# A change to a kernel

A Trainium2 kernel in raw Bass. Each change is traced through the code before it is run; then its result is given, and at the end why.

## The inputs

From the reference program:

~~~python
kernel_name = 'mk_adaln_d1_jaxref_r8_610ca8'
~~~

The reference program's inputs, by name, type and shape:

~~~text
L0_attn_hidden_states: float32 [1, 1024, 512]
L0_attn_scales_q: float32 [4, 4096]
L0_attn_scales_k: float32 [4, 1024]
L0_attn_scales_v: float32 [4, 1024]
L0_attn_scales_o: float32 [32, 512]
L0_attn_qw_q: int32 [512, 4096]
L0_attn_qw_k: int32 [512, 1024]
L0_attn_qw_v: int32 [512, 1024]
L0_attn_qw_o: int32 [4096, 512]
L0_ffn_W_gate: float16 [1792, 512]
L0_ffn_W_up: float16 [1792, 512]
L0_ffn_W_down: float16 [512, 1792]
L0_c: float32 [1, 512]
L0_wmod: float32 [512, 3072]
~~~

## The kernel

This version passes the check below. Parts that the changes do not touch are left out, as marked.

~~~python
from contextlib import ExitStack
from concourse import mybir
ALU = mybir.AluOpType
ACT = mybir.ActivationFunctionType
AX = mybir.AxisListType
F32 = mybir.dt.float32
F32R = mybir.dt.float32r
BF16 = mybir.dt.bfloat16
F16 = mybir.dt.float16
I32 = mybir.dt.int32
P = 128
S, H = 1024, 512
NH, NKV, HD = 32, 8, 128
HPG = NH // NKV
M = 1792
KT = H // P
ST = S // P
QB = 512
NB = S // QB
TPB = QB // P
UNITS = NB * HPG
TILES = UNITS * TPB
JOBS = 2 + 2 * HPG
JWK, JWV, JWQ, JWO = 0, 1, 2, 2 + HPG
SCALE = float(HD) ** -0.5
EPS = 1e-5
ZERO = 8.0
MT = M // P
NSMALL = 256
def f32(ap):
    return ap.bitcast(F32)
class Allocator:
    def __init__(self, nc, ctx):
        self.nc, self.ctx = nc, ctx
    def sbuf(self, name, shape, dt=F32):
        return self.ctx.enter_context(self.nc.sbuf_tensor(name, shape, dt))
    def sbuf_shared(self, name, shape, shared_shape=None):
        with self.nc.sbuf_tensor(name + "_place", shared_shape or shape, F32) as place:
            pass
        return self.sbuf(name, shape, F32R), place
    def psum(self, name, shape, dt=F32):
        return self.ctx.enter_context(self.nc.psum_tensor(name, shape, dt))
    def sem(self, name):
        return self.ctx.enter_context(self.nc.semaphore(name))
class Normalise:
    def __init__(self, al, tag, x, xn, z, shift, scale1, ident, hT_hi, hT_lo):
        self.x, self.xn, self.z, self.shift, self.scale1 = x, xn, z, shift, scale1
        self.ident, self.hT_hi, self.hT_lo = ident, hT_hi, hT_lo
        (self.stats_done, self.aggr_done, self.var_done, self.std_done, self.rstd_done, self.xn_done, self.turned,
         self.modulated, self.hi_done, self.lo_done) = (
            al.sem(tag + n) for n in ("stats_done", "aggr_done", "var_done", "std_done", "rstd_done", "xn_done",
                                      "turned", "modulated", "hi_done", "lo_done"))
    def use(self, banks, columns=None):
        self.banks = banks
        if columns is not None:
            self.stats, self.mv, self.var, self.std, self.rstd, self.fix = columns
    def tokens_dve(self, dve, b):
# ... lines 58 to 78 left out
        for i in tiles:
            dve.tensor_scalar(self.xn[:, i, :], x[:, i, :], mv[:, i, 0:1], rstd[:, i:i + 1],
                              ALU.subtract, ALU.mult).then_inc(self.xn_done, 1)
    def root_act(self, act, b):
        half = slice(b * TPB, (b + 1) * TPB)
        act.wait_ge(self.var_done, b + 1)
        act.activation(self.std[:, half], self.var[:, half], ACT.Sqrt).then_inc(self.std_done, 1)
    def piece_pe(self, pe, n):
        b, kt = n // KT, n % KT
        if kt == 0:
            pe.wait_ge(self.xn_done, (b + 1) * TPB)
        banks = len(self.banks)
        if n >= banks:
            pe.wait_ge(self.modulated, n - banks + 1)
        for t in range(TPB):
            mm = pe.transpose(self.banks[n % banks][:, t * P:(t + 1) * P],
                              self.xn[:, b * TPB + t, kt * P:(kt + 1) * P], self.ident[:, :])
        mm.then_inc(self.turned, 1)
    def piece_act(self, act, n):
        b, kt = n // KT, n % KT
        act.wait_ge(self.turned, n + 1)
        if n >= 2:
            act.wait_ge(self.lo_done, n - 1)
        act.activation(self.z[:, n % 2, :], self.banks[n % len(self.banks)], ACT.Identity,
                       bias=self.shift[:, kt:kt + 1], scale=self.scale1[:, kt:kt + 1]).then_inc(self.modulated, 1)
        act.wait_ge(self.modulated, n + 1)
        act.copy(self.hT_hi[:, kt, b * QB:(b + 1) * QB], self.z[:, n % 2, :]).then_inc(self.hi_done, 1)
    def piece_lo(self, eng, n):
        b, kt = n // KT, n % KT
        c = slice(b * QB, (b + 1) * QB)
        eng.wait_ge(self.hi_done, n + 1)
        eng.tensor_tensor(self.hT_lo[:, kt, c], self.z[:, n % 2, :], f32(self.hT_hi[:, kt, c]),
                          ALU.subtract).then_inc(self.lo_done, 1)
def chunks_of(n):
    b, t = n // (HPG * TPB), n % TPB
    first = n if b == 0 else HPG * TPB + 2 * (n - HPG * TPB)
    width = b * TPB + t + 1
    return [(first + k, TPB * k, min(TPB, width - TPB * k)) for k in range(b + 1)]
CHUNKS = HPG * TPB * 3
def attention_phase(nc, hT_hi, hT_lo, acc, ident, masks, kT_hi, kT_lo, pT_hi, pT_lo, x, z2, norm2, gates, mod_cols, raw,
                    raw_loaded, ffn_dram, x_dram, wmod_dram, c_dram,
                    wjobs, sjobs, cos_dram, sin_dram, ident_dram, masks_dram, r_scratch):
    identb, maskb = masks[:, 0, :], masks[:, 1, :]
    ctx = ExitStack()
    with ctx:
        al = Allocator(nc, ctx)
        sbuf, psum, sem = al.sbuf, al.psum, al.sem
        cosT, sinT = sbuf("cosT", [P, S]), sbuf("sinT", [P, S])
        v_hi, v_lo = sbuf("v_hi", [P, ST, HD], F32R), sbuf("v_lo", [P, ST, HD], F32R)
        kv_parts = [al.sbuf_shared(n, [P, KT, HD], [P, H]) for n in ("wk_hi", "wk_lo", "wv_hi", "wv_lo")]
        q_parts = [[al.sbuf_shared(f"wq_{n}{h}", [P, KT, HD], [P, H]) for n in ("hi", "lo")] for h in range(HPG)]
        (wk_hi, wk_lo, wv_hi, wv_lo), kv_places = [x[0] for x in kv_parts], [x[1] for x in kv_parts]
        wq_hi, wq_lo = [x[0][0] for x in q_parts], [x[1][0] for x in q_parts]
# ... lines 132 to 144 left out
        r_spread = z2
# ... lines 146 to 148 left out
        row_recip = sbuf("row_recip", [P, 2, TPB])
        ps = psum("ps", [P, 8, 512])
        SCORES = [ps[:, 0:2, :].rearrange("p a n -> p (a n)"), ps[:, 2:4, :].rearrange("p a n -> p (a n)")]
        TURN, CTX, PROJ = [ps[:, 4, :], ps[:, 5, :]], ps[:, 6, :], ps[:, 7, :]
# ... lines 153 to 159 left out
        norm = Normalise(al, "n1_", x, xn, z, mod1[:, 0:KT], mod1[:, KT:2 * KT], ident, hT_hi, hT_lo)
        norm.use(TURN, columns)
        norm2.use(TURN, columns)
        MOD2 = [(2, kv_places, roped_k[:, 0, :]),
                (5, kv_places, roped_k[:, 1, :]),
                (3, q_places[0], w_scale[:, 0, :]),
                (4, q_places[1], w_scale[:, 1, :])]
        MOD2_LOAD, MOD2_SUM = (0, 3, 4, 5), (2, 4, 6, 7)
        c_loaded, consts_loaded, wmod_loaded = sem("c_loaded"), sem("consts_loaded"), sem("wmod_loaded")
        x_loaded = [sem(f"x_loaded{b}") for b in range(NB)]
        silu_done, ones_ready = sem("silu_done"), sem("ones_ready")
        mod1_sums, mod1_ready, mod1_copied = sem("mod1_sums"), sem("mod1_ready"), sem("mod1_copied")
        mod2_loaded, mod2_sums, mod2_ready, mod2_steps = (
            sem(n) for n in ("mod2_loaded", "mod2_sums", "mod2_ready", "mod2_steps"))
        x_again = [sem(f"x_again{b}") for b in range(NB)]
        gate_ready, gate_copied = sem("gate_ready"), sem("gate_copied")
        residual_scaled = [sem("residual_scaled_pool"), sem("residual_scaled_dve")]
        residual_added = [sem(f"residual_added{b}") for b in range(NB)]
        tables_loaded = sem("tables_loaded")
        w_loaded = [sem("w_loaded0"), sem("w_loaded1")]
        w_dequant, w_hi_done, w_lo_done = sem("w_dequant"), sem("w_hi_done"), sem("w_lo_done")
        k_proj, k_swapped, k_cos, k_sin, k_roped, k_hi_done, k_lo_done = (
            sem(n) for n in ("k_proj", "k_swapped", "k_cos", "k_sin", "k_roped", "k_hi_done", "k_lo_done"))
        v_proj, v_copied, v_turned, v_hi_done, v_lo_done = (
            sem(n) for n in ("v_proj", "v_copied", "v_turned", "v_hi_done", "v_lo_done"))
        q_proj, q_swapped, q_cos, q_sin, q_roped, q_hi_done, q_lo_done = (
            sem(n) for n in ("q_proj", "q_swapped", "q_cos", "q_sin", "q_roped", "q_hi_done", "q_lo_done"))
        scores_ready, min_ready, probs_ready = sem("scores_ready"), sem("min_ready"), sem("probs_ready")
        turn_ready, turn_hi, turn_lo = sem("turn_ready"), sem("turn_hi"), sem("turn_lo")
        recip_ready, r_stored, r_loaded = sem("recip_ready"), sem("r_stored"), sem("r_loaded")
        ctx_ready, ctx_scaled, ctx_hi_done, ctx_lo_done = (
            sem(n) for n in ("ctx_ready", "ctx_scaled", "ctx_hi_done", "ctx_lo_done"))
        out_ready, out_added = sem("out_ready"), sem("out_added")
        block = ctx.enter_context(nc.Block())
        PV_AT = (0, 2)
        OUT_AT = HPG + 1
        OUT_SLOTS = ((0, 1), (0, 2), (1, 0), (1, 1))
        def over_groups(body):
            for g in range(NKV):
                body(g, g == 0, g == NKV - 1)
        JOBS_IN = ([], [], [JWO], [JWO + 1, JWO + 2], [JWO + 3, JWQ], [JWK, JWQ + 1], [JWV, JWQ + 2], [JWQ + 3])
        AHEAD = JWO
        def jobs_in(g, u, last):
            before = sum(len(x) for x in JOBS_IN[:u])
            jobs = []
            for i, k in enumerate(JOBS_IN[u]):
                if k >= JWO:
                    jobs.append((g, k, AHEAD + g * JOBS + before + i, (before + i) % 2))
                elif not last:
                    jobs.append((g + 1, k, AHEAD + g * JOBS + before + i, (before + i) % 2))
            return jobs
        def all_jobs(g, last):
            return [j for u in range(UNITS) for j in jobs_in(g, u, last)]
        def out_tile(g, u, t, first):
            if u == 0:
                return None if first else (1, t, g * ST - TPB + t, CTX)
            if (u - OUT_AT, t) in OUT_SLOTS:
                i = OUT_SLOTS.index((u - OUT_AT, t))
                return 0, i, g * ST + i, PROJ
            return None
        def q_quarters(u, t, last):
            if last and u + 2 >= UNITS:
                return []
            if u == OUT_AT:
                return {3: [0, 1, 2, 3]}.get(t, [])
            if u == OUT_AT + 1:
                return {2: [0, 1], 3: [2, 3]}.get(t, [])
            return {1: [0, 1], 2: [2], 3: [3]}.get(t, [])
        def ctx_split_slot(u):
            return (u + 2, 2) if u == HPG else (u + 2, 0)
        def w_parts(k):
            if k == JWK:
                hi, lo = wk_hi, wk_lo
            elif k == JWV:
                hi, lo = wv_hi, wv_lo
            elif k < JWO:
                hi, lo = wq_hi[k - JWQ], wq_lo[k - JWQ]
            else:
                return wo_hi[k - JWO][:, :], wo_lo[k - JWO][:, :]
            return hi[:, :, :].rearrange("p t n -> p (t n)"), lo[:, :, :].rearrange("p t n -> p (t n)")
        def turned_parts(n, j0, nj):
            b, t = n // (HPG * TPB), n % TPB
            at = j0 + TPB * (1 - b)
            return pT_hi[:, at:at + nj, t * P:(t + 1) * P], pT_lo[:, at:at + nj, t * P:(t + 1) * P]
        def chunk(bank, nj):
            return TURN[bank][:, 0:nj * P].rearrange("p (j q) -> p j q", q=P)
        KEYS, VALUES = [ps[:, 0, :], ps[:, 1, :]], [ps[:, 2, :], ps[:, 3, :]]
        GATE_ROWS = [PROJ, TURN[1]]
        VTURN = ps[:, 4:6, :].rearrange("p a n -> p (a n)")
        def gate_tile(eng, i, scaled):
            eng.tensor_tensor(acc[:, i, :], acc[:, i, :], gates[:, 0, :], ALU.mult).then_inc(scaled, 1)
        def add_x(eng, i, scaled, count, done):
            eng.wait_ge(scaled, count)
            eng.tensor_tensor(acc[:, i, :], acc[:, i, :], x[:, i, :], ALU.add).then_inc(done, 1)
        @block.sync
        def _(sp):
            def load_job(g, k, slot):
                sp.dma_start(w_int[:, slot, :], wjobs[g, k]).then_inc(w_loaded[slot], 16)
                sp.dma_start(w_scale[:, slot, :], sjobs[g, k].partition_broadcast(P)).then_inc(w_loaded[slot], 16)
            def spread_recip(g, u):
                sp.wait_ge(recip_ready, g * UNITS + u + 1)
                sp.dma_start(r_scratch[u % 2].rearrange("(t p) -> p t", p=P), row_recip[:, u % 2, :],
                             allow_slow_non_contiguous=True).then_inc(r_stored, 16)
                sp.wait_ge(r_stored, (g * UNITS + u + 1) * 16)
                sp.dma_start(r_spread[:, u % 2, :], r_scratch[u % 2].partition_broadcast(P)).then_inc(r_loaded, 16)
            def load_x(b, loaded):
                sp.dma_start(x[:, b * TPB:(b + 1) * TPB, :],
                             x_dram[b * QB:(b + 1) * QB, :].rearrange("(t p) n -> p t n", p=P)).then_inc(loaded[b], 16)
            def load_mod2(j):
                col, places, _ = MOD2[j]
                for kt in range(KT):
                    sp.dma_start(places[kt][:, :], wmod_dram[kt * P:(kt + 1) * P, col * H:(col + 1) * H])\
                        .then_inc(mod2_loaded, 16)
            sp.dma_start(c_col[:, :], c_dram).then_inc(c_loaded, 16)
            load_x(0, x_loaded)
            for j, w in enumerate((w_shift, w_scale1)):
                sp.dma_start(w[:, :, :], wmod_dram[:, j * H:(j + 1) * H].rearrange("(t p) n -> p t n", p=P))\
                    .then_inc(wmod_loaded, 16)
            sp.dma_start(ident[:, :], ident_dram).then_inc(consts_loaded, 16)
            sp.dma_start(masks[:, :, :], masks_dram).then_inc(consts_loaded, 16)
            load_job(0, 0, 0)
            load_x(1, x_loaded)
            for k in range(1, AHEAD):
                if k >= 2:
                    sp.wait_ge(w_dequant, k - 1)
                load_job(0, k, k % 2)
                if k == 1:
                    sp.dma_start(cosT[:, :], cos_dram).then_inc(tables_loaded, 16)
                    sp.dma_start(sinT[:, :], sin_dram).then_inc(tables_loaded, 16)
            for g, k, number, slot in all_jobs(0, False)[:2]:
                sp.wait_ge(w_dequant, number - 1)
                load_job(g, k, slot)
            def body(g, first, last):
                jobs = [(x[0], x[1]) for x in all_jobs(g, last)[2:]]
                if not last:
                    jobs += [(g + 1, JWO), (g + 1, JWO + 1)]
                for u in range(UNITS):
                    for _, _, number, slot in jobs_in(g, u, last):
                        if jobs:
                            sp.wait_ge(w_dequant, number + 1)
                            load_job(*jobs.pop(0), slot)
                    spread_recip(g, u)
                    if last and u in MOD2_LOAD:
                        j = MOD2_LOAD.index(u)
                        if j == 0:
                            sp.wait_ge(v_proj, NKV * NB)
                        elif j == 1:
                            sp.wait_ge(mod2_sums, KT)
                        else:
                            sp.wait_ge(q_proj, g * UNITS + HPG + 2 * (j - 1))
                        load_mod2(j)
                if last:
                    sp.wait_ge(ctx_ready, NKV * UNITS)
                    for b in range(NB):
                        load_x(b, x_again)
                    for s in range(2):
                        sp.dma_start(raw[:, s, :], ffn_dram[s]).then_inc(raw_loaded[s], 16)
            for g in range(NKV):
                body(g, g == 0, g == NKV - 1)
        @block.gpsimd
        def _(pool):
            pool.memset(ones[:, :], 1.0).then_inc(ones_ready, 1)
            def w_lo(number, k, slot):
                hi, lo = w_parts(k)
                pool.wait_ge(w_hi_done, number + 1)
                pool.tensor_tensor(lo, w_full[:, slot, :], f32(hi), ALU.subtract).then_inc(w_lo_done, 1)
            def q_add(unit):
                pool.wait_ge(q_sin, unit + 1)
                pool.tensor_tensor(roped[:, :], cosed, sined, ALU.add).then_inc(q_roped, 1)
            def ctx_lo_part(g, u):
                pool.wait_ge(ctx_hi_done, g * UNITS + u + 1)
                pool.tensor_tensor(ctx_lo[:, u % HPG, :], ctx_full[:, :], f32(ctx_hi[:, u % HPG, :]),
                                   ALU.subtract).then_inc(ctx_lo_done, 1)
            w_lo(0, 0, 0)
            for n in range(KT):
# ... lines 335 to 373 left out
        def _(act):
            def w_hi(number, k, slot):
                act.wait_ge(w_dequant, number + 1)
                act.copy(w_parts(k)[0], w_full[:, slot, :]).then_inc(w_hi_done, 1)
            def swap_halves(src):
                act.copy(swapped[0:64, :], src[64:128, :])
                return act.copy(swapped[64:128, :], src[0:64, :])
            def q_swap(unit, src):
                act.wait_ge(q_proj, unit + 1)
                swap_halves(src).then_inc(q_swapped, 1)
            def q_hi(unit, u):
                act.wait_ge(q_roped, unit + 1)
                act.copy(qT_hi[:, u % 2, :], roped[:, :]).then_inc(q_hi_done, 1)
            def turn(g, n):
                for c, j0, nj in chunks_of(n):
                    act.wait_ge(turn_ready, g * CHUNKS + c + 1)
                    act.copy(turned_parts(n, j0, nj)[0], chunk(c % 2, nj)).then_inc(turn_hi, 1)
            def ctx_hi_part(g, u):
                act.wait_ge(ctx_scaled, g * UNITS + u + 1)
                if u == HPG:
                    act.wait_ge(out_ready, g * ST + TPB)
                act.copy(ctx_hi[:, u % HPG, :], ctx_full[:, :]).then_inc(ctx_hi_done, 1)
            def k_swap(g, half):
                act.wait_ge(k_proj, g * NB + half + 1)
                if half:
                    act.wait_ge(k_sin, g * NB + half)
                swap_halves(KEYS[half]).then_inc(k_swapped, 1)
            def k_hi(g, half):
                act.wait_ge(k_roped, g * NB + half + 1)
                act.copy(kT_hi[:, half * QB:(half + 1) * QB], roped_k[:, half, :]).then_inc(k_hi_done, 1)
            def v_copy(g, half):
                act.wait_ge(v_proj, g * NB + half + 1)
                act.copy(vT[:, half * QB:(half + 1) * QB], VALUES[half]).then_inc(v_copied, 1)
            def v_hi_part(g):
                act.wait_ge(v_turned, g + 1)
                act.copy(v_hi[:, :, :].rearrange("p t d -> p (t d)"), VTURN).then_inc(v_hi_done, 1)
            act.wait_ge(c_loaded, 16)
            act.activation(c_silu[:, :], c_col[:, :], ACT.Silu).then_inc(silu_done, 1)
# ... lines 412 to 436 left out
            def body(g, first, last):
                for n in range(TILES):
                    u, t = n // TPB, n % TPB
                    width = (u // HPG * TPB + t + 1) * P
                    more = not (last and u == UNITS - 1)
                    if t == 0 and more:
                        q_swap(g * UNITS + u + 1, PROJ)
                    if n >= 2:
                        turn(g, n - 2)
                    act.wait_ge(min_ready, g * TILES + n + 1)
                    act.activation(probs[:, n % 2, 0:width], SCORES[n % 2][:, 0:width], ACT.Exp,
                                   bias=neg_max[:, n % 2:n % 2 + 1], scale=-1.0,
                                   accum_out=row_sum[:, u % 2, t:t + 1]).then_inc(probs_ready, 1)
                    if t == 1 and more:
                        q_hi(g * UNITS + u + 1, u + 1)
                    for w in range(UNITS):
                        if ctx_split_slot(w) == (u, t):
                            ctx_hi_part(g, w)
                    jobs = jobs_in(g, u, last)
                    if 2 <= t < 2 + len(jobs):
                        _, k, number, slot = jobs[t - 2]
                        w_hi(number, k, slot)
                ctx_hi_part(g, UNITS - 2)
                if not last:
                    k_swap(g + 1, 0)
                    k_swap(g + 1, 1)
                turn(g, TILES - 2)
                if not last:
                    k_hi(g + 1, 0)
                    v_copy(g + 1, 0)
                turn(g, TILES - 1)
                if not last:
                    k_hi(g + 1, 1)
                    v_copy(g + 1, 1)
                ctx_hi_part(g, UNITS - 1)
                if not last:
                    v_hi_part(g + 1)
                else:
                    for j in range(2):
                        act.wait_ge(gate_ready, j + 1)
                        act.copy(gates[:, j, :], GATE_ROWS[j]).then_inc(gate_copied, 1)
                    norm2.root_act(act, 0)
                    for n in range(KT):
# ... lines 480 to 483 left out
        def _(dve):
            def dequant(g, k, number, slot, count):
                dve.wait_ge(w_loaded[slot], count * 32)
                if not (isinstance(number, int) and number < 2):
                    dve.wait_ge(w_lo_done, number - 1)
                dve.scalar_tensor_tensor(out=w_full[:, slot, :], in0=w_int[:, slot, :], scalar=-ZERO,
                                         in1=w_scale[:, slot, :], op0=ALU.add, op1=ALU.mult).then_inc(w_dequant, 1)
            def q_rope(unit, u, src, first=False):
                c = slice(u // HPG * QB, (u // HPG + 1) * QB)
                dve.wait_ge(q_swapped, unit + 1)
                if not first:
                    dve.wait_ge(q_roped, unit)
                dve.scalar_tensor_tensor(out=cosed, in0=src, scalar=-SCALE, in1=cosT[:, c],
                                         op0=ALU.mult, op1=ALU.mult).then_inc(q_cos, 1)
                dve.scalar_tensor_tensor(out=sined, in0=swapped[:, :], scalar=-SCALE, in1=sinT[:, c],
                                         op0=ALU.mult, op1=ALU.mult).then_inc(q_sin, 1)
            def q_lo_part(unit, u):
                dve.wait_ge(q_hi_done, unit + 1)
                dve.tensor_tensor(qT_lo[:, u % 2, :], roped[:, :], f32(qT_hi[:, u % 2, :]),
                                  ALU.subtract).then_inc(q_lo_done, 1)
            def k_rope(g, half):
                c = slice(half * QB, (half + 1) * QB)
                i = g * NB + half + 1
                dve.wait_ge(k_swapped, i)
                dve.tensor_tensor(roped_k[:, half, :], KEYS[half], cosT[:, c], ALU.mult).then_inc(k_cos, 1)
                if not isinstance(g, int) or g:
                    dve.wait_ge(q_roped, g * UNITS + 1)
                dve.tensor_tensor(sined, swapped[:, :], sinT[:, c], ALU.mult).then_inc(k_sin, 1)
                dve.wait_ge(k_cos, i)
                dve.wait_ge(k_sin, i)
                dve.tensor_tensor(roped_k[:, half, :], roped_k[:, half, :], sined, ALU.add).then_inc(k_roped, 1)
                dve.wait_ge(k_roped, i)
            def k_lo_part(g, half):
                c = slice(half * QB, (half + 1) * QB)
                dve.wait_ge(k_hi_done, g * NB + half + 1)
                dve.tensor_tensor(kT_lo[:, c], roped_k[:, half, :], f32(kT_hi[:, c]),
                                  ALU.subtract).then_inc(k_lo_done, 1)
            def v_lo_part(g):
                dve.wait_ge(v_hi_done, g + 1)
                dve.tensor_tensor(v_lo[:, :, :].rearrange("p t d -> p (t d)"), VTURN,
                                  f32(v_hi[:, :, :].rearrange("p t d -> p (t d)")), ALU.subtract).then_inc(v_lo_done, 1)
            def turn(g, n):
                for c, j0, nj in chunks_of(n):
                    hi, lo = turned_parts(n, j0, nj)
                    dve.wait_ge(turn_hi, g * CHUNKS + c + 1)
                    dve.tensor_tensor(lo, chunk(c % 2, nj), f32(hi), ALU.subtract).then_inc(turn_lo, 1)
            def recip(g, u):
                dve.wait_ge(probs_ready, g * TILES + (u + 1) * TPB)
                dve.reciprocal(row_recip[:, u % 2, :], row_sum[:, u % 2, :]).then_inc(recip_ready, 1)
            def ctx_scale(g, u):
                dve.wait_ge(ctx_ready, g * UNITS + u + 1)
                dve.wait_ge(r_loaded, (g * UNITS + u + 1) * 16)
                dve.wait_ge(ctx_lo_done, g * UNITS + u + 1)
                dve.tensor_tensor(ctx_full[:, :], CTX, r_spread[:, u % 2, :], ALU.mult).then_inc(ctx_scaled, 1)
            def out_add(number, tile, src):
                dve.wait_ge(out_ready, number + 1)
                dve.tensor_tensor(acc[:, tile, :], src, acc[:, tile, :], ALU.add).then_inc(out_added, 1)
            def weigh(rows, kt, total, sums, count):
                if kt == 0:
                    dve.tensor_scalar(total, rows, c_silu[:, kt:kt + 1], None, ALU.mult).then_inc(sums, 1)
                else:
                    dve.wait_ge(sums, count)
                    dve.scalar_tensor_tensor(out=total, in0=rows, scalar=c_silu[:, kt:kt + 1], in1=total,
                                             op0=ALU.mult, op1=ALU.add).then_inc(sums, 1)
            def mod2_sum(j, kt):
                _, places, total = MOD2[j]
                dve.wait_ge(mod2_loaded, 16 * (j + 1) * KT)
                weigh(places[kt][:, :], kt, total, mod2_sums, j * KT + kt)
            def mod2_columns():
                gates, rest = slice(0, 2 * KT), slice(2 * KT, 3 * KT)
                dve.wait_ge(mod2_ready, 1)
                dve.tensor_scalar(mod_sign[:, :], PROJ[:, gates], 0.0, 2.0, ALU.is_ge, ALU.mult).then_inc(mod2_steps, 1)
                dve.tensor_scalar(mod_mag[:, :], PROJ[:, gates], -1.0, None, ALU.mult).then_inc(mod2_steps, 1)
                dve.tensor_copy(mod_cols[:, rest], PROJ[:, rest]).then_inc(mod2_steps, 1)
                dve.tensor_scalar(mod_cols[:, 3 * KT:4 * KT], PROJ[:, 3 * KT:4 * KT], 1.0, None,
                                  ALU.add).then_inc(mod2_steps, 1)
                dve.wait_ge(mod2_steps, 4)
                dve.tensor_tensor(mod_mag[:, :], mod_mag[:, :], PROJ[:, gates], ALU.max).then_inc(mod2_steps, 1)
                dve.wait_ge(mod2_steps, 5)
                dve.tensor_scalar(mod_mag[:, :], mod_mag[:, :], 0.25, None, ALU.max).then_inc(mod2_steps, 1)
                dve.wait_ge(mod2_steps, 6)
                dve.scalar_tensor_tensor(out=mod_cols[:, gates], in0=mod_sign[:, :], scalar=-1.0, in1=mod_mag[:, :],
                                         op0=ALU.add, op1=ALU.mult).then_inc(mod2_steps, 1)
            dve.wait_ge(x_loaded[0], 16)
            norm.tokens_dve(dve, 0)
# ... lines 569 to 597 left out
            def body(g, first, last):
                pending = None
                for n in range(TILES):
# ... lines 601 to 603 left out
                    if t == 0 and u:
                        recip(g, u - 1)
                    dve.wait_ge(scores_ready, g * TILES + n + 1)
                    dve.tensor_reduce(neg_max[:, n % 2:n % 2 + 1], SCORES[n % 2][:, 0:width], AX.X,
                                      ALU.min).then_inc(min_ready, 1)
# ... lines 609 to 643 left out
                dve.tensor_tensor(ctx_lo[:, HPG - 1, :], ctx_full[:, :], f32(ctx_hi[:, HPG - 1, :]),
                                  ALU.subtract).then_inc(ctx_lo_done, 1)
                if not last:
                    v_lo_part(g + 1)
# ... lines 648 to 668 left out
        def _(pe):
            def projected(out, w_hi, w_lo, b, tiles=range(KT)):
                c = slice(b * QB, (b + 1) * QB)
                for kt in tiles:
                    pe.matmul(out, w_hi[:, kt, :], hT_hi[:, kt, c], start=(kt == 0), stop=False)
                    pe.matmul(out, w_hi[:, kt, :], hT_lo[:, kt, c], start=False, stop=False)
                    mm = pe.matmul(out, w_lo[:, kt, :], hT_hi[:, kt, c], start=False, stop=(kt == KT - 1))
                return mm
            def scores(g, n):
                u, t = n // TPB, n % TPB
                i = (u // HPG) * TPB + t
                out = SCORES[n % 2]
                if t == 0:
                    pe.wait_ge(q_lo_done, g * UNITS + u + 1)
                if n == 0:
                    pe.wait_ge(k_lo_done, (g + 1) * NB)
                elif n >= 2:
                    pe.wait_ge(probs_ready, g * TILES + n - 1)
                width = (i + 1) * P
                q = slice(t * P, (t + 1) * P)
                for c0 in range(0, width, 512):
                    c = slice(c0, c0 + max(NSMALL, min(512, width - c0)))
                    pe.matmul(out[:, c], qT_hi[:, u % 2, q], kT_hi[:, c], start=True, stop=False)
                    pe.matmul(out[:, c], qT_hi[:, u % 2, q], kT_lo[:, c], start=False, stop=False)
                    pe.matmul(out[:, c], qT_lo[:, u % 2, q], kT_hi[:, c], start=False, stop=(c0 + 512 < width))
                pe.matmul(out[:, i * P:(i + 1) * P], identb, maskb, start=False, stop=True).then_inc(scores_ready, 1)
            def turn(g, n):
                pe.wait_ge(probs_ready, g * TILES + n + 1)
                for c, j0, nj in chunks_of(n):
                    if c >= 2:
                        pe.wait_ge(turn_lo, g * CHUNKS + c - 1)
                    else:
                        pe.wait_ge(v_lo_done, g + 1)
                    for j in range(nj):
                        mm = pe.transpose(TURN[c % 2][:, j * P:(j + 1) * P],
                                          probs[:, n % 2, (j0 + j) * P:(j0 + j + 1) * P], ident[:, :])
                    mm.then_inc(turn_ready, 1)
            def times_v(g, u, side):
                b = u // HPG
                last_chunk = chunks_of(u * TPB + 2 * side + 1)[-1][0]
                pe.wait_ge(turn_lo, g * CHUNKS + last_chunk + 1)
                if u == 0 and side == 0:
                    pe.wait_ge(out_added, 1 + g * ST)
                elif side == 0:
                    pe.wait_ge(ctx_scaled, g * UNITS + u)
                c = slice(side * 2 * P, (side + 1) * 2 * P)
                tiles = b * TPB + 2 * side + 2
                for j in range(tiles):
                    at = j + TPB * (1 - b)
                    pe.matmul(CTX[:, c], v_hi[:, j, :], pT_hi[:, at, c], start=(j == 0), stop=False)
                    pe.matmul(CTX[:, c], v_hi[:, j, :], pT_lo[:, at, c], start=False, stop=False)
                    mm = pe.matmul(CTX[:, c], v_lo[:, j, :], pT_hi[:, at, c], start=False, stop=(j == tiles - 1))
                if side == 1:
                    mm.then_inc(ctx_ready, 1)
            def project_out(tt, out):
                q = slice(tt * P, (tt + 1) * P)
                for h in range(HPG):
                    pe.matmul(out, ctx_hi[:, h, q], wo_hi[h][:, :], start=(h == 0), stop=False)
                    pe.matmul(out, ctx_hi[:, h, q], wo_lo[h][:, :], start=False, stop=False)
                    mm = pe.matmul(out, ctx_lo[:, h, q], wo_hi[h][:, :], start=False, stop=(h == HPG - 1))
                mm.then_inc(out_ready, 1)
            def keys(g):
                for half in range(NB):
                    projected(KEYS[half], wk_hi, wk_lo, half).then_inc(k_proj, 1)
            def values(g, half):
                if half == 0 and not (isinstance(g, int) and g == 0):
                    pe.wait_ge(probs_ready, g * TILES)
                projected(VALUES[half], wv_hi, wv_lo, half).then_inc(v_proj, 1)
            def turn_values(g):
                pe.wait_ge(v_copied, (g + 1) * NB)
                for j in range(ST):
                    mm = pe.transpose(VTURN[:, j * P:(j + 1) * P], vT[:, j * P:(j + 1) * P], ident[:, :])
                mm.then_inc(v_turned, 1)
            def mod_columns(out, sums, ready):
                for j, rows in enumerate(sums):
                    for kt in range(KT):
                        mm = pe.matmul(out[:, j * KT + kt:j * KT + kt + 1], rows[:, kt * P:(kt + 1) * P], ones[:, :],
                                       start=True, stop=True)
                mm.then_inc(ready, 1)
            pe.wait_ge(ones_ready, 1)
            pe.wait_ge(mod1_sums, 2 * KT)
# ... lines 750 to 771 left out
            def output(g, u, t, first):
                tile = out_tile(g, u, t, first)
                if tile is not None:
                    b, i, number, bank = tile
                    if i == 0:
                        pe.wait_ge(ctx_lo_done, 1 + (g * UNITS + HPG if b == 0 else g * UNITS))
                    if b == 0 and i in (0, 2):
                        pe.wait_ge(q_cos, g * UNITS + u + 2)
                    elif i:
                        pe.wait_ge(out_added, 1 + number)
                    project_out(i, bank)
            def queries(g, u, t, last):
                quarters = q_quarters(u, t, last)
                if quarters:
                    w = (u + 2) % UNITS
                    if quarters[0] == 0:
# ... lines 788 to 791 left out
                        if u + 2 >= UNITS:
                            k = JWQ + w % HPG
                            number = [x[2] for x in all_jobs(g, last) if x[1] == k][0]
                            pe.wait_ge(w_lo_done, number + 1)
                    mm = projected(PROJ, wq_hi[w % HPG], wq_lo[w % HPG], w // HPG, quarters)
                    if quarters[-1] == KT - 1:
                        mm.then_inc(q_proj, 1)
            def body(g, first, last):
                for n in range(TILES):
# ... lines 801 to 803 left out
                    elif not last:
                        pe.wait_ge(probs_ready, g * TILES + n)
                        keys(g + 1)
                    if u and t in PV_AT:
                        times_v(g, u - 1, PV_AT.index(t))
                    if u:
                        output(g, u, t, first)
                    queries(g, u, t, last)
                    if not u:
                        output(g, u, t, first)
                    if n:
                        turn(g, n - 1)
                if not last:
                    values(g + 1, 0)
                turn(g, TILES - 1)
                if last:
                    pe.wait_ge(mod2_sums, len(MOD2) * KT)
                    pe.wait_ge(out_added, 1 + g * ST + TPB)
                    mod_columns(PROJ, [total for _, _, total in MOD2], mod2_ready)
                times_v(g, UNITS - 1, 0)
                times_v(g, UNITS - 1, 1)
                if not last:
                    values(g + 1, 1)
                    scores(g + 1, 0)
                    pe.wait_ge(turn_lo, (g + 1) * CHUNKS)
                    turn_values(g + 1)
                else:
                    pe.wait_ge(mod2_steps, 7)
                    for j in range(2):
                        for kt in range(KT):
                            col = mod_cols[:, j * KT + kt:j * KT + kt + 1]
                            mm = pe.matmul(GATE_ROWS[j][:, kt * P:(kt + 1) * P], col.to_broadcast([P, P]), ident[:, :],
                                           start=True, stop=True)
                        mm.then_inc(gate_ready, 1)
                    pe.wait_ge(ctx_lo_done, 1 + NKV * UNITS)
                    for i in range(TPB):
                        project_out(i, ps[:, i, :])
                    pe.wait_ge(gate_copied, 2)
# ... lines 842 to 844 left out
def ffn_phase(nc, hT_hi, hT_lo, x, norm2, gate, raw, loaded, ffn_dram, out_dram):
    ctx = ExitStack()
    with ctx:
        al = Allocator(nc, ctx)
        sbuf, psum, sem = al.sbuf, al.psum, (lambda n: al.sem("ffn_" + n))
# ... lines 850 to 860 left out
        PAIRS = MT // 2
        norm2.use([ps[:, 4 + k, :] for k in range(KT)])
        def over_steps(eng, body, first=0, after=None):
            for b in range(NB):
                for i in range(first):
                    for s in range(2):
                        body(b, i, s)
                with eng.Fori(first, PAIRS - 1) as i:
                    for s in range(2):
                        body(b, i, s)
                for s in range(2):
                    body(b, PAIRS - 1, s)
                if after is not None:
                    after(b)
        @block.sync
        def _(sp):
            def body(b, i, s):
                if isinstance(i, int):
                    if b == NB - 1:
                        return
                    i_next = 0
                else:
                    i_next = i + 1
                sp.wait_ge(down_cast, b * MT + i * 2 + s + 1)
                sp.dma_start(raw[:, s, :], ffn_dram[i_next * 2 + s]).then_inc(loaded[s], 16)
            over_steps(sp, body)
            for i in range(ST):
                sp.wait_ge(added, i + 1)
                sp.dma_start(out_dram[i * P:(i + 1) * P, :], x[:, i, :]).then_inc(stored, 16)
            sp.wait_ge(stored, 16 * ST)
        @block.gpsimd
        def _(pool):
            for n in range(KT, NB * KT):
                norm2.piece_lo(pool, n)
        @block.scalar
        def _(act):
            for n in range(KT, NB * KT):
                norm2.piece_act(act, n)
            def body(b, i, s):
                m = b * MT + i * 2 + s
                act.wait_ge(gate_up, m + 1)
                act.activation(gated[:, s, :], ps[:, 2 * s, :], ACT.Silu).then_inc(silued, 1)
                act.wait_ge(product, m + 1)
                act.copy(mid_hi[s][:, :], mid[:, s, :]).then_inc(hi_done, 1)
            over_steps(act, body)
        @block.vector
        def _(dve):
            def cast_gu(count, s):
                dve.wait_ge(loaded[s], count * 16)
                dve.tensor_copy(w_gu[s][:, :, :].rearrange("p a n -> p (a n)"), raw[:, s, 0:2 * H]).then_inc(gu_cast, 1)
            def cast_down(s):
                dve.tensor_copy(w_down[s][:, :], raw[:, s, 2 * H:3 * H]).then_inc(down_cast, 1)
            def body(b, i, s):
# ... lines 914 to 924 left out
                dve.tensor_tensor(mid_lo[s][:, :], mid[:, s, :], f32(mid_hi[s][:, :]),
                                  ALU.subtract).then_inc(lo_done, 1)
            def after(b):
                dve.wait_ge(down, (b + 1) * MT)
                for t in range(TPB):
                    i = b * TPB + t
                    dve.tensor_tensor(fin[:, t, :], ps[:, 4 + t, :], gate, ALU.mult).then_inc(scaled, 1)
                    dve.wait_ge(scaled, i + 1)
                    dve.tensor_tensor(x[:, i, :], x[:, i, :], fin[:, t, :], ALU.add).then_inc(added, 1)
# ... lines 934 to 938 left out
        def _(pe):
            for n in range(KT, NB * KT):
                norm2.piece_pe(pe, n)
            def project(b, i, s):
# ... lines 943 to 949 left out
                for a in range(2):
                    for kt in range(KT):
                        pe.matmul(ps[:, 2 * s + a, :], w_gu[s][:, a * KT + kt, :], hT_hi[:, kt, c],
                                  start=(kt == 0), stop=False)
                        mm = pe.matmul(ps[:, 2 * s + a, :], w_gu[s][:, a * KT + kt, :], hT_lo[:, kt, c],
                                       start=False, stop=(kt == KT - 1))
                mm.then_inc(gate_up, 1)
            def project_down(m, s, first=False, last=False):
                pe.wait_ge(lo_done, m + 1)
                for t in range(TPB):
                    q = slice(t * P, (t + 1) * P)
                    pe.matmul(ps[:, 4 + t, :], mid_hi[s][:, q], w_down[s][:, :], start=first, stop=False)
                    mm = pe.matmul(ps[:, 4 + t, :], mid_lo[s][:, q], w_down[s][:, :], start=False, stop=last)
                mm.then_inc(down, 1)
            def body(b, i, s):
                project(b, i, s)
                m = b * MT + i * 2 + s
                if isinstance(i, int) and i == 0 and s == 0:
                    return
                first = isinstance(i, int) and i == 0
                if first and not b:
                    pe.wait_ge(norm2.modulated, NB * KT)
                if first and b:
                    pe.wait_ge(added, b * TPB)
                project_down(m - 1, 1 - s, first=first)
            def after(b):
                project_down((b + 1) * MT - 1, 1, last=True)
            over_steps(pe, body, first=1, after=after)
def build(nc, x, wmod, c, wjobs, sjobs, ffn, cos, sin, ident_dram, masks_dram, r_scratch, out):
    ctx = ExitStack()
    with ctx:
# ... lines 981 to 983 left out
        ident = al.sbuf("ident", [P, P])
# ... lines 985 to 988 left out
        with nc.sbuf_tensor("raw", [P, 2, 3 * H], F16) as raw:
# ... lines 990 to 998 left out
def kernel(L0_attn_hidden_states, L0_attn_scales_q, L0_attn_scales_k, L0_attn_scales_v, L0_attn_scales_o,
# ... lines 1000 to 1004 left out
    def by_head(w, heads):
        return w.reshape(-1, P, heads, HD).transpose(2, 1, 0, 3).reshape(heads, P, -1)
    def scale_by_head(s, heads):
        return s.reshape(KT, heads, HD).transpose(1, 0, 2).reshape(heads, H)
    def jobs(k, v, q, o):
        return np.ascontiguousarray(np.concatenate(
            [k[:, None], v[:, None], q.reshape(NKV, HPG, *q.shape[1:]), o.reshape(NKV, HPG, *o.shape[1:])], axis=1))
    def array(a):
        return np.asarray(a)
# ... lines 1014 to 1017 left out
    def ffn_side(w):
        return w.reshape(MT, P, KT, P).transpose(0, 3, 2, 1).reshape(MT, P, H)
# ... lines 1020 to 1034 left out
    aps = {n: nc.dram_tensor("in_" + n, a.shape, mybir.dt.from_np(a.dtype), kind="ExternalInput").ap()
           for n, a in arrays.items()}
    r_scratch = nc.dram_tensor("r_scratch", (2, QB), F32, kind="Internal").ap()
    out = nc.dram_tensor("out", (S, H), F32, kind="ExternalOutput").ap()
# ... lines 1039 to 1043 left out
~~~

## The check

Each version is built for the chip and then run in the instruction-level simulator with its race detector on. The run must end, and the outputs must be finite and agree with the reference within bounds. A version can fail by a data race, a semaphore race, a deadlock, NaN or inf, wrong values, a read of memory that it has not written, or a refusal by the build. The simulator fills memory that was never written with NaN and refuses most reads of bytes that still belong to an earlier tile.

## Change 1, to the kernel above

~~~diff
--- before.py
+++ after.py
@@ -115,6 +115,14 @@
     width = b * TPB + t + 1
     return [(first + k, TPB * k, min(TPB, width - TPB * k)) for k in range(b + 1)]
 CHUNKS = HPG * TPB * 3
+def bank_uses():
+    uses = []
+    for n in range(TILES):
+        uses += [("T", c) for c, _, _ in chunks_of(n)]
+        if n and n % TPB == 0:
+            uses.append(("R", n // TPB - 1))
+    return uses + [("R", UNITS - 1)]
+USES = bank_uses()
 def attention_phase(nc, hT_hi, hT_lo, acc, ident, masks, kT_hi, kT_lo, pT_hi, pT_lo, x, z2, norm2, gates, mod_cols, raw,
                     raw_loaded, ffn_dram, x_dram, wmod_dram, c_dram,
                     wjobs, sjobs, cos_dram, sin_dram, ident_dram, masks_dram, r_scratch):
@@ -169,8 +177,8 @@
         x_loaded = [sem(f"x_loaded{b}") for b in range(NB)]
         silu_done, ones_ready = sem("silu_done"), sem("ones_ready")
         mod1_sums, mod1_ready, mod1_copied = sem("mod1_sums"), sem("mod1_ready"), sem("mod1_copied")
-        mod2_loaded, mod2_sums, mod2_ready, mod2_steps = (
-            sem(n) for n in ("mod2_loaded", "mod2_sums", "mod2_ready", "mod2_steps"))
+        mod2_loaded = [sem(f"mod2_loaded{j}") for j in range(len(MOD2))]
+        mod2_sums, mod2_ready, mod2_steps = sem("mod2_sums"), sem("mod2_ready"), sem("mod2_steps")
         x_again = [sem(f"x_again{b}") for b in range(NB)]
         gate_ready, gate_copied = sem("gate_ready"), sem("gate_copied")
         residual_scaled = [sem("residual_scaled_pool"), sem("residual_scaled_dve")]
@@ -186,7 +194,7 @@
             sem(n) for n in ("q_proj", "q_swapped", "q_cos", "q_sin", "q_roped", "q_hi_done", "q_lo_done"))
         scores_ready, min_ready, probs_ready = sem("scores_ready"), sem("min_ready"), sem("probs_ready")
         turn_ready, turn_hi, turn_lo = sem("turn_ready"), sem("turn_hi"), sem("turn_lo")
-        recip_ready, r_stored, r_loaded = sem("recip_ready"), sem("r_stored"), sem("r_loaded")
+        recip_ready, r_turned, r_copied = sem("recip_ready"), sem("r_turned"), sem("r_copied")
         ctx_ready, ctx_scaled, ctx_hi_done, ctx_lo_done = (
             sem(n) for n in ("ctx_ready", "ctx_scaled", "ctx_hi_done", "ctx_lo_done"))
         out_ready, out_added = sem("out_ready"), sem("out_added")
@@ -241,6 +249,18 @@
             b, t = n // (HPG * TPB), n % TPB
             at = j0 + TPB * (1 - b)
             return pT_hi[:, at:at + nj, t * P:(t + 1) * P], pT_lo[:, at:at + nj, t * P:(t + 1) * P]
+        def bank_of(kind, number):
+            return (USES.index((kind, number))) % 2
+        def wait_bank(eng, g, kind, number):
+            at = USES.index((kind, number))
+            if at < 2 and g == 0:
+                return
+            before, k = USES[at - 2]
+            gb = g if at >= 2 else g - 1
+            if before == "T":
+                eng.wait_ge(turn_lo, gb * CHUNKS + k + 1)
+            else:
+                eng.wait_ge(r_copied, gb * UNITS + k + 1)
         def chunk(bank, nj):
             return TURN[bank][:, 0:nj * P].rearrange("p (j q) -> p j q", q=P)
         KEYS, VALUES = [ps[:, 0, :], ps[:, 1, :]], [ps[:, 2, :], ps[:, 3, :]]
@@ -256,12 +276,6 @@
             def load_job(g, k, slot):
                 sp.dma_start(w_int[:, slot, :], wjobs[g, k]).then_inc(w_loaded[slot], 16)
                 sp.dma_start(w_scale[:, slot, :], sjobs[g, k].partition_broadcast(P)).then_inc(w_loaded[slot], 16)
-            def spread_recip(g, u):
-                sp.wait_ge(recip_ready, g * UNITS + u + 1)
-                sp.dma_start(r_scratch[u % 2].rearrange("(t p) -> p t", p=P), row_recip[:, u % 2, :],
-                             allow_slow_non_contiguous=True).then_inc(r_stored, 16)
-                sp.wait_ge(r_stored, (g * UNITS + u + 1) * 16)
-                sp.dma_start(r_spread[:, u % 2, :], r_scratch[u % 2].partition_broadcast(P)).then_inc(r_loaded, 16)
             def load_x(b, loaded):
                 sp.dma_start(x[:, b * TPB:(b + 1) * TPB, :],
                              x_dram[b * QB:(b + 1) * QB, :].rearrange("(t p) n -> p t n", p=P)).then_inc(loaded[b], 16)
@@ -269,7 +283,7 @@
                 col, places, _ = MOD2[j]
                 for kt in range(KT):
                     sp.dma_start(places[kt][:, :], wmod_dram[kt * P:(kt + 1) * P, col * H:(col + 1) * H])\
-                        .then_inc(mod2_loaded, 16)
+                        .then_inc(mod2_loaded[j], 16)
             sp.dma_start(c_col[:, :], c_dram).then_inc(c_loaded, 16)
             load_x(0, x_loaded)
             for j, w in enumerate((w_shift, w_scale1)):
@@ -298,7 +312,6 @@
                         if jobs:
                             sp.wait_ge(w_dequant, number + 1)
                             load_job(*jobs.pop(0), slot)
-                    spread_recip(g, u)
                     if last and u in MOD2_LOAD:
                         j = MOD2_LOAD.index(u)
                         if j == 0:
@@ -387,7 +400,12 @@
             def turn(g, n):
                 for c, j0, nj in chunks_of(n):
                     act.wait_ge(turn_ready, g * CHUNKS + c + 1)
-                    act.copy(turned_parts(n, j0, nj)[0], chunk(c % 2, nj)).then_inc(turn_hi, 1)
+                    act.copy(turned_parts(n, j0, nj)[0], chunk(bank_of("T", c), nj)).then_inc(turn_hi, 1)
+            def r_copy(g, u):
+                act.wait_ge(r_turned, g * UNITS + u + 1)
+                if g or u >= 2:
+                    act.wait_ge(ctx_scaled, g * UNITS + u - 1)
+                act.copy(r_spread[:, u % 2, :], TURN[bank_of("R", u)]).then_inc(r_copied, 1)
             def ctx_hi_part(g, u):
                 act.wait_ge(ctx_scaled, g * UNITS + u + 1)
                 if u == HPG:
@@ -443,6 +461,8 @@
                         q_swap(g * UNITS + u + 1, PROJ)
                     if n >= 2:
                         turn(g, n - 2)
+                    if u and t == 2:
+                        r_copy(g, u - 1)
                     act.wait_ge(min_ready, g * TILES + n + 1)
                     act.activation(probs[:, n % 2, 0:width], SCORES[n % 2][:, 0:width], ACT.Exp,
                                    bias=neg_max[:, n % 2:n % 2 + 1], scale=-1.0,
@@ -465,6 +485,7 @@
                     k_hi(g + 1, 0)
                     v_copy(g + 1, 0)
                 turn(g, TILES - 1)
+                r_copy(g, UNITS - 1)
                 if not last:
                     k_hi(g + 1, 1)
                     v_copy(g + 1, 1)
@@ -526,13 +547,15 @@
                 for c, j0, nj in chunks_of(n):
                     hi, lo = turned_parts(n, j0, nj)
                     dve.wait_ge(turn_hi, g * CHUNKS + c + 1)
-                    dve.tensor_tensor(lo, chunk(c % 2, nj), f32(hi), ALU.subtract).then_inc(turn_lo, 1)
+                    dve.tensor_tensor(lo, chunk(bank_of("T", c), nj), f32(hi), ALU.subtract).then_inc(turn_lo, 1)
             def recip(g, u):
                 dve.wait_ge(probs_ready, g * TILES + (u + 1) * TPB)
+                if g or u >= 2:
+                    dve.wait_ge(r_turned, g * UNITS + u - 1)
                 dve.reciprocal(row_recip[:, u % 2, :], row_sum[:, u % 2, :]).then_inc(recip_ready, 1)
             def ctx_scale(g, u):
                 dve.wait_ge(ctx_ready, g * UNITS + u + 1)
-                dve.wait_ge(r_loaded, (g * UNITS + u + 1) * 16)
+                dve.wait_ge(r_copied, g * UNITS + u + 1)
                 dve.wait_ge(ctx_lo_done, g * UNITS + u + 1)
                 dve.tensor_tensor(ctx_full[:, :], CTX, r_spread[:, u % 2, :], ALU.mult).then_inc(ctx_scaled, 1)
             def out_add(number, tile, src):
@@ -547,7 +570,7 @@
                                              op0=ALU.mult, op1=ALU.add).then_inc(sums, 1)
             def mod2_sum(j, kt):
                 _, places, total = MOD2[j]
-                dve.wait_ge(mod2_loaded, 16 * (j + 1) * KT)
+                dve.wait_ge(mod2_loaded[j], 16 * KT)
                 weigh(places[kt][:, :], kt, total, mod2_sums, j * KT + kt)
             def mod2_columns():
                 gates, rest = slice(0, 2 * KT), slice(2 * KT, 3 * KT)
@@ -696,13 +719,20 @@
                 pe.wait_ge(probs_ready, g * TILES + n + 1)
                 for c, j0, nj in chunks_of(n):
                     if c >= 2:
-                        pe.wait_ge(turn_lo, g * CHUNKS + c - 1)
+                        wait_bank(pe, g, "T", c)
                     else:
                         pe.wait_ge(v_lo_done, g + 1)
                     for j in range(nj):
-                        mm = pe.transpose(TURN[c % 2][:, j * P:(j + 1) * P],
+                        mm = pe.transpose(TURN[bank_of("T", c)][:, j * P:(j + 1) * P],
                                           probs[:, n % 2, (j0 + j) * P:(j0 + j + 1) * P], ident[:, :])
                     mm.then_inc(turn_ready, 1)
+            def turn_recips(g, u):
+                pe.wait_ge(recip_ready, g * UNITS + u + 1)
+                wait_bank(pe, g, "R", u)
+                for t in range(TPB):
+                    mm = pe.transpose(TURN[bank_of("R", u)][:, t * P:(t + 1) * P],
+                                      row_recip[:, u % 2, t:t + 1].to_broadcast([P, P]), ident[:, :])
+                mm.then_inc(r_turned, 1)
             def times_v(g, u, side):
                 b = u // HPG
                 last_chunk = chunks_of(u * TPB + 2 * side + 1)[-1][0]
@@ -813,9 +843,12 @@
                         output(g, u, t, first)
                     if n:
                         turn(g, n - 1)
+                    if u and t == 1:
+                        turn_recips(g, u - 1)
                 if not last:
                     values(g + 1, 0)
                 turn(g, TILES - 1)
+                turn_recips(g, UNITS - 1)
                 if last:
                     pe.wait_ge(mod2_sums, len(MOD2) * KT)
                     pe.wait_ge(out_added, 1 + g * ST + TPB)
@@ -826,9 +859,12 @@
                     values(g + 1, 1)
                     scores(g + 1, 0)
                     pe.wait_ge(turn_lo, (g + 1) * CHUNKS)
+                    pe.wait_ge(r_copied, (g + 1) * UNITS)
                     turn_values(g + 1)
                 else:
                     pe.wait_ge(mod2_steps, 7)
+                    pe.wait_ge(turn_lo, (g + 1) * CHUNKS)
+                    pe.wait_ge(r_copied, (g + 1) * UNITS)
                     for j in range(2):
                         for kt in range(KT):
                             col = mod_cols[:, j * KT + kt:j * KT + kt + 1]
~~~

### Trace

1. Hunks in order.
- `bank_uses`/`USES`: one list of uses of the TURN banks (4 and 5), "T" chunks and "R" reciprocal uses.
- `mod2_loaded`: one semaphore becomes four.
- `r_stored`, `r_loaded` become `r_turned`, `r_copied`.
- `bank_of`, `wait_bank`: bank and reuse wait from `USES`.
- SP: `spread_recip` and its call removed; `load_mod2` increments `mod2_loaded[j]`.
- ACT: `turn` takes its bank from `bank_of`; new `r_copy` (TURN to `r_spread`) at t == 2 and at group end.
- DVE: `turn` bank; `recip` waits `r_turned`; `ctx_scale` waits `r_copied`; `mod2_sum` waits 64 on its own semaphore.
- PE: `turn` waits through `wait_bank`; new `turn_recips` at t == 1 and at group end; two added waits before `turn_values` and before the gate rows.

2. Does the list match issue order? HPG = TPB = 4, UNITS = 8, TILES = 32, CHUNKS = 48. Tiles 0..15 have one chunk each, tiles 16..31 two. The list begins T0 T1 T2 T3 T4 R0 T5; its middle is T16 T17 R3 T18 T19; its tail is T44 T45 T46 T47 R7 (indices 51..55). Length is 56, an even number, so parity carries across groups. PE at n = 5 issues `turn(g, 4)` then `turn_recips(g, 0)`: T4, R0. At n = 17 it issues T16, T17, R3. At the end it issues tile 31, then R7. ACT at n = 6 runs `turn(g, 4)`, then `r_copy(g, 0)`; at n = 18 `turn(g, 16)`, then `r_copy(g, 3)`. The three agree.

3. Can a bank be rewritten before its readers finish? T5 is index 6 and waits on index 4, T4: `turn_lo` ≥ g·48+5. DVE's read follows ACT's through `turn_hi`, so both readers are done. T6, index 7, waits on R0: `r_copied` ≥ g·8+1, ACT being the only reader. R0, index 5, waits on T3. Chunks 0 and 1 wait `v_lo_done`; in a later group that follows `turn_values`, which now waits for `turn_lo` (g+1)·48 and `r_copied` (g+1)·8. The bank that R7 held is therefore free before VTURN is written. The gate rows, which use TURN[1], carry the same two waits. Banks are handed over whole, so no PSUM collision arises here.

4. Are the values right? `row_recip[:, u % 2, t:t + 1].to_broadcast([P, P])` gives in[q, j] = recip[q] for tile t. The Trainium skill's TensorE page defines the transpose as `in.T @ identity`, so out[j, q] = recip[q] on every partition, in columns t·128 to t·128+127. That is the layout the removed DRAM round trip made: index t·P+p, broadcast to all partitions. Operands and output are F32 by the printed defaults; four 128-column writes fill one 2 KiB bank; the same step-0 broadcast is already a PE operand in the gate matmul. ACT may read PSUM and write SBUF.

5. Reuse of `row_recip`: `recip(g, 2)` waits `r_turned` ≥ g·8+1, so the transposes of unit 0 are done; for g = 1, u = 0 the threshold is 7, unit 6 of group 0. Reuse of `r_spread`: `r_copy(g, 2)` waits `ctx_scaled` ≥ g·8+1, meaning unit 0 was scaled; u = 0 of group 1 waits 7. Both are correct off-by-two waits. `ctx_scale(g, u)` waits `r_copied` g·8+u+1, exactly its own copy. After the last unit, `z2` is free for norm2 because ACT passes `ctx_hi_part(g, 7)`, which waits for the last scale.

6. Does a wait close a cycle? For tiles below 16, R at n = 4u+1 waits for tile 4u−1, two tiles back. For u ≥ 4, R3 (index 26 for T16,T17,R3 read as T16 two places before) waits on T16 itself: PE at n = 17 stops until DVE has subtracted chunk 16. The index needs correcting: T16 is preceded by 16 T and 3 R, so it is index 19, T17 is 20 and R3 is 21; 21−2 = 19, and the conclusion stands. Chain: T16 issued, ACT `turn(g, 16)` at its n = 18 before `r_copy`, before min_ready of 18; then DVE `turn(g, 16)`. ACT needs exp 17, hence scores 17, already issued earlier. If DVE turns tile n−2 after the reduce of tile n, it needs scores 18. Lines 801 to 803 are left out; the `elif` with `probs_ready, g * TILES + n` suggests that scores of n+1 stand at the head of iteration n, so scores 18 precede the stop.

7. Would DVE reach `turn(g, 16)` only after something PE issues later? `ctx_scale(g, 3)` needs `ctx_ready` from `times_v(g, 3, 1)` at PE n = 18, after the stop. If it stood before `turn(g, 16)` in DVE's stream there would be a cycle; a lag of three tiles would also make one, needing scores 19. The DVE body at lines 609 to 643 is left out, so neither can be read. ACT turns tile n−2 at iteration n, and the earlier PE waits already demanded `turn_lo` of tile n−2 by PE iteration n for tiles above 16, which fits a DVE lag of two but does not settle it. No printed line shows a cycle.

8. Group end: PE `turn_recips(g, 7)` waits `recip_ready` g·8+8 and T46. ACT's `turn(g, 31)` comes before `r_copy(g, 7)`. ACT before that needs `v_proj` half 0, issued earlier by `values(g + 1, 0)`, and `ctx_scaled` of unit 6, whose `times_v` ran at n = 30. `k_hi(g + 1, 1)` now stands behind `r_copy`; it needs DVE's final `recip` to precede `k_lo_part(g + 1, 1)`, a call that is not printed. `times_v(g, 7, 1)` already needed all `turn_lo`, so `turn(31)` on DVE precedes the last scale.

9. What did SP lose with `spread_recip`? Loads keep `w_dequant` number+1 before refilling a slot. `load_mod2(0)` keeps `v_proj` 16, which follows the key projections; j = 1 keeps `mod2_sums` 4; j = 2 and 3 keep `q_proj` 62 and 64, covering heads 0,1 and 2,3. The final x and raw loads keep `ctx_ready` 64; the transposes that read `row_recip` precede that matmul, and matmuls complete in program order. With SP running ahead, two mod2 loads may overlap; the separate semaphores close that, since 4 DMAs of 16 must all land to reach 64. This matches the DMA page's warning about a shared count.

10. Weighing. Banks, counts, layout and reuse waits close on printed lines. Riskiest is the R use in tiles from 16 up, whose bank wait is on the tile just turned; ACT's `turn(g, n - 2)` before `r_copy(g, u - 1)` closes the ACT side, while DVE's order is unseen. The forecast is a pass, with a deadlock as the remaining risk.

Verdict before the run: it passes the check (chance of passing: 77 in 100).

### Result

The version passed the check.

## Why change 1 passed

A near version failed with a semaphore race:

~~~text
SemaphoreRace: DVE (I-5723) waits for semaphore $132 mod2_loaded >= 128, which can be met by SP (I-305) (incremented it to 80), SP (I-306) (incremented it to 96), SP (I-307) (incremented it to 112), SP (I-308) (incremented it to 128) and also by SP (I-310) (incremented it to 144), SP (I-311) (incremented it to 160), SP (I-312) (incremented it to 176), SP (I-313) (incremented it to 192): on hardware the wait may pass after either.
~~~

From that version to this one:

~~~diff
--- before.py
+++ after.py
@@ -178,6 +178,6 @@
         silu_done, ones_ready = sem("silu_done"), sem("ones_ready")
         mod1_sums, mod1_ready, mod1_copied = sem("mod1_sums"), sem("mod1_ready"), sem("mod1_copied")
-        mod2_loaded, mod2_sums, mod2_ready, mod2_steps = (
-            sem(n) for n in ("mod2_loaded", "mod2_sums", "mod2_ready", "mod2_steps"))
+        mod2_loaded = [sem(f"mod2_loaded{j}") for j in range(len(MOD2))]
+        mod2_sums, mod2_ready, mod2_steps = sem("mod2_sums"), sem("mod2_ready"), sem("mod2_steps")
         x_again = [sem(f"x_again{b}") for b in range(NB)]
         gate_ready, gate_copied = sem("gate_ready"), sem("gate_copied")
@@ -284,5 +284,5 @@
                 for kt in range(KT):
                     sp.dma_start(places[kt][:, :], wmod_dram[kt * P:(kt + 1) * P, col * H:(col + 1) * H])\
-                        .then_inc(mod2_loaded, 16)
+                        .then_inc(mod2_loaded[j], 16)
             sp.dma_start(c_col[:, :], c_dram).then_inc(c_loaded, 16)
             load_x(0, x_loaded)
@@ -571,5 +571,5 @@
             def mod2_sum(j, kt):
                 _, places, total = MOD2[j]
-                dve.wait_ge(mod2_loaded, 16 * (j + 1) * KT)
+                dve.wait_ge(mod2_loaded[j], 16 * KT)
                 weigh(places[kt][:, :], kt, total, mod2_sums, j * KT + kt)
             def mod2_columns():
~~~

The fragile place is `mod2_loaded`. In the kernel before the change, `spread_recip(g, u)` ran before each late `load_mod2`. At u = 4 it held SP at `sp.wait_ge(recip_ready, g * UNITS + u + 1)`, 61 in the last group, before the loads of j = 2. DVE counts that reciprocal at u = 5, likely after its j = 1 wait, which `MOD2_SUM` places at u = 4 (the call is left out).

The change removes that hold. What remains, `q_proj` ≥ 62, says nothing about whether the j = 1 loads have landed. In the near version all loads share one semaphore, so DVE's j = 1 wait for 128 (16·2·4) can be met by I-305 to I-308 (80 to 128) or by I-310 to I-313 (144 to 192), as the message says.

Here `.then_inc(mod2_loaded[j], 16)` gives each load its own count, and `dve.wait_ge(mod2_loaded[j], 16 * KT)` asks for 64, the whole of its four DMAs. No other increment can meet it. The rule comes from the message; the Trainium skill's DMA page states the same hazard: completions of a later DMA on a shared semaphore can fill an earlier one's count.

On a chip. No chip run of this version is shown, and a pass in the simulator leaves that open.

The trace in hindsight. The forecast was right. Step 9 decided it: it asked what SP lost with `spread_recip`, listed the waits that the loads keep, found that two mod2 loads may overlap, and closed that with the separate semaphores and the count 64. Its thresholds recount: `v_proj` 16, `mod2_sums` 4, `q_proj` 62 and 64.

Step 1 miscounts its "two added waits": at those places the diff adds three, `r_copied` before `turn_values` (whose `turn_lo` wait was already there) and both `turn_lo` and `r_copied` before the gate rows. Step 6 gave R3 a wrong index and corrected it itself to 21, waiting on T16 at 19.

Steps 6, 7 and 8 rested on left-out lines: the head of PE's loop and DVE's body. The pass settles their open doubt for the simulator: no cycle closes between R3's bank wait and DVE's `turn` and `ctx_scale`, nor at the group end through `k_hi(g + 1, 1)`.

To carry over. When a change removes a block from a DMA-issuing queue, list the waits that go with it, and check whether any semaphore shared by several DMA groups relied on them to hold the next group back until the earlier group's wait had passed or the increments it counts had all landed.
